# A change to a kernel

A Trainium2 kernel in raw Bass. Each change is traced through the code before it is run; then its result is given, and at the end why.

## The inputs

The reference program's inputs, by name, type and shape:

~~~text
x: float32 [1, 256, 1024]
ctx_4096: float32 [1, 4096, 1024]
L0_xattn_Wq: float32 [1536, 1024]
L0_xattn_Wk: float32 [384, 1024]
L0_xattn_Wv: float32 [384, 1024]
L0_xattn_Wo: float32 [1024, 1536]
L0_attn_w_q: float32 [1024, 1024]
L0_attn_w_k: float32 [1024, 1024]
L0_attn_w_v: float32 [1024, 1024]
L0_attn_w_out: float32 [1024, 1024]
L0_ffn_route_w: float32 [8, 1024]
L0_ffn_A: float32 [8, 16, 1024]
L0_ffn_Bw: float32 [8, 1024, 16]
L1_xattn_Wq: float32 [1024, 1024]
L1_xattn_Wk: float32 [1024, 256]
L1_xattn_Wv: float32 [1024, 256]
L1_xattn_Wo: float32 [1024, 1024]
L1_attn_Wq: float32 [1024, 1024]
L1_attn_Wk: float32 [1024, 256]
L1_attn_Wv: float32 [1024, 256]
L1_attn_Wo: float32 [1024, 1024]
L1_attn_cos: float32 [1024, 32]
L1_attn_sin: float32 [1024, 32]
L1_ffn_rmsnorm_weight: float32 [1024]
L1_ffn_Wg: float32 [2752, 1024]
L1_ffn_Wu: float32 [2752, 1024]
L1_ffn_Wd: float32 [1024, 2752]
~~~

## The kernel

This version passes the check below. Parts that the changes do not touch are left out, as marked.

~~~python
from contextlib import ExitStack
import numpy as np
import concourse.bass as bass
from concourse import mybir
F32 = mybir.dt.float32
F32R = mybir.dt.float32r
BF16 = mybir.dt.bfloat16
ALU = mybir.AluOpType
ACT = mybir.ActivationFunctionType
AX_X = mybir.AxisListType.X
P = 128
BANK = 512
ROUND = 12582912.0
QMAX = 127.0
class Signal:
    def __init__(self, semaphore):
        self.semaphore, self.value = semaphore, 0
    def after(self, instruction, step=1):
        instruction.then_inc(self.semaphore, step)
        self.value += step
        return (self, self.value)
class Feed:
    def __init__(self, queue, wait, buffers, signals, pieces, first=()):
        self.queue, self.wait, self.buffers, self.signals = queue, wait, buffers, signals
        self.pieces, self.loaded, self.taken = pieces, [], 0
        for _ in range(min(len(buffers), len(pieces))):
            self.load(first)
    def load(self, events):
        n = len(self.loaded)
        if n == len(self.pieces):
            return
        slot = n % len(self.buffers)
        self.wait(self.queue, *events)
        for destination, source in self.pieces[n](self.buffers[slot]):
            event = self.signals[slot].after(self.queue.dma_start(destination, source), 16)
        self.loaded.append(event)
    def take(self):
        n = self.taken
        self.taken += 1
        return self.buffers[n % len(self.buffers)], self.loaded[n]
    def release(self, *events):
        self.load(events)
def build(nc, a, out, stop=99):
    T = 256
    D = 1024
    CTX = 4096
    TT, KT = T // P, D // P
    waited = {}
    with ExitStack() as ctx:
        def signal(name):
            return Signal(ctx.enter_context(nc.semaphore(name)))
        def wait(engine, *events):
            for event in events:
                if event is None:
                    continue
                s, value = event
                if waited.get((id(engine), id(s)), 0) < value:
                    engine.wait_ge(s.semaphore, value)
                    waited[(id(engine), id(s))] = value
        pe, act, dve, pool, sp = nc.tensor, nc.scalar, nc.vector, nc.gpsimd, nc.sync
        pe_done, act_done, dve_done, pool_done = (signal(f"{n}_done") for n in ("pe", "act", "dve", "pool"))
        PE, ACTE, DVE, POOL = pe_done.after, act_done.after, dve_done.after, pool_done.after
        def so_far(engine_done):
            return (engine_done, engine_done.value)
        def sb(stack, name, shape, dtype=F32):
            return stack.enter_context(nc.sbuf_tensor(name, shape, dtype))
        psum = ctx.enter_context(nc.psum_tensor("psum", [P, 8, BANK], F32))
        bank_read = [None] * 8
# ... lines 69 to 75 left out
        FF = 2752
        FT = -(-FF // P)
        NQ = 2 * FT + KT
# ... lines 79 to 103 left out
        def take_stats(t, h):
            return DVE(dve.bn_stats(stats[:, t, h, :], x[:, t, h * BANK:(h + 1) * BANK]))
        def layernorm(xn, free=()):
            wait(dve, stats_ready, *free)
            for t in range(TT):
                e = DVE(dve.bn_aggr(moments[:, t, :], stats[:, t].rearrange("p h s -> p (h s)")))
            r, e = inverse_root(moments[:, :, 1], 1e-5, e)
            wait(dve, e)
            for t in range(TT):
                e = DVE(dve.tensor_scalar(xn[:, t, :], x[:, t, :], moments[:, t, 0:1], r[:, t:t + 1],
                                          ALU.subtract, ALU.mult))
            return e
# ... lines 116 to 135 left out
        def halve(src, high, low, ready, free=(), low_free=()):
            wait(act, *ready, *free)
            e_high = ACTE(act.activation(high, src, ACT.Copy))
            wait(dve, e_high, *free, *low_free)
            return e_high, DVE(dve.tensor_tensor(low, src, high.bitcast(F32), ALU.subtract))
        def turn_split(src, high, low, ready, banks, free=()):
            done = []
# ... lines 143 to 156 left out
            def __init__(self, tile, rows, k=P):
                self.tile, self.rows, self.k = tile, rows, k
            def ap(self, r, width):
                return self.tile[0:self.k, r * width:(r + 1) * width]
        class Panels:
            def __init__(self, feed, shapes):
                self.feed, self.shapes, self.n = feed, shapes, 0
            def take(self):
                tile, arrived = self.feed.take()
                rows, k = self.shapes[self.n]
                self.n += 1
                return Panel(tile, rows, k), arrived
            def release(self, *events):
                self.feed.release(*events)
        class Splitter:
            UNIT = 2
            def __init__(self, tiles, panels, count):
                self.tiles, self.panels, self.left = tiles, panels, count
                self.ready, self.read, self.n, self.taken = [], [None] * len(tiles), 0, 0
                self.panel, self.row = None, 0
            def ahead(self):
                if self.n < len(self.tiles) and self.taken == 0:
                    self.prepare()
            def prepare(self):
                if self.panel is None:
                    if not self.left:
                        return
                    self.left -= 1
                    (self.panel, self.arrived), self.row = self.panels.take(), 0
                k, at = self.panel.k, slice(self.row * BANK, (self.row + self.UNIT) * BANK)
                slot = self.n % len(self.tiles)
                high, low = (z[0:k, :] for z in self.tiles[slot])
                _, e = halve(self.panel.tile[0:k, at], high, low, [self.arrived], [self.read[slot]])
                self.ready.append((Panel(self.tiles[slot][0], self.UNIT, k), Panel(self.tiles[slot][1], self.UNIT, k), e))
                self.n += 1
                self.row += self.UNIT
# ... lines 193 to 195 left out
            def take(self):
                return self.ready.pop(0)
            def release(self, event):
                self.read[self.taken % len(self.tiles)] = event
                self.taken += 1
                self.prepare()
        def linear_split(stationary, splitter, halves, banks, consume, beside=None):
            for n in range(halves):
                own = [banks[(TT * n + t) % len(banks)] for t in range(TT)]
                wait(pe, *(bank_read[b] for b in own))
                k = 0
                while k < len(stationary):
                    w_high, w_low, arrived = splitter.take()
                    wait(pe, arrived)
                    for r in range(w_high.rows):
                        high, low, ready = stationary[k]
                        wait(pe, ready)
                        for t in range(TT):
                            o, ts = psum[:, own[t], :], slice(t * P, (t + 1) * P)
                            pe.matmul(o, high[:, ts], w_high.ap(r, BANK), start=k == 0, stop=False)
                            pe.matmul(o, high[:, ts], w_low.ap(r, BANK), start=False, stop=False)
                            mm = pe.matmul(o, low[:, ts], w_high.ap(r, BANK), start=False,
                                           stop=k == len(stationary) - 1)
                        k += 1
                    e = PE(mm)
                    if k < len(stationary):
                        splitter.release(e)
                        if beside and k in (4, 8):
                            beside.pop(0)()
                for t in range(TT):
                    bank_read[own[t]] = consume(n, t, psum[:, own[t], :], e)
                splitter.release(e)
                if beside and len(stationary) == 8:
                    beside.pop(0)()
        def linear(stationary, ready, panels, halves, banks, consume, width=BANK):
            wait(pe, *ready)
            for n in range(halves):
                own = [banks[(TT * n + t) % len(banks)] for t in range(TT)]
                wait(pe, *(bank_read[b] for b in own))
                k = 0
                while k < len(stationary):
                    w, arrived = panels.take()
                    wait(pe, arrived)
                    for r in range(w.rows):
                        for t in range(TT):
                            mm = pe.matmul(psum[:, own[t], 0:width], stationary[k][:, t * P:t * P + P],
                                           w.ap(r, width), start=k == 0, stop=k == len(stationary) - 1)
                        k += 1
                    e = PE(mm)
                    panels.release(e)
                for t in range(TT):
                    bank_read[own[t]] = consume(n, t, psum[:, own[t], 0:width], e)
        def add_to_x(n, t, product, event):
            nonlocal x_ready, stats_ready
            wait(dve, event)
            block = x[:, t, n * BANK:(n + 1) * BANK]
            x_ready = DVE(dve.tensor_tensor(block, product, block, ALU.add))
            read = x_ready
            wait(dve, x_ready)
            stats_ready = take_stats(t, n)
            return read
        def invert_row(rows, result, turned, few, ready):
            n = rows.shape[-1]
            wait(dve, ready)
            read = DVE(dve.transpose(turned, rows))
            wait(dve, read)
            wait(dve, DVE(dve.reciprocal(few, turned.rearrange("p (b j) -> p b j", j=32)[:, :, 0])))
            return read, DVE(dve.transpose(result, few.unsqueeze(2).broadcast_to([32, n // 32, 32])))
        H0, KV0, HD0 = 16, 4, 96
        G0 = H0 // KV0
        KV1, HD1 = 8, 32
        G1 = 4
        S0 = CTX + T
        CH = 256
        NCH = S0 // CH
        VW = P
        NS0 = S0 // P
        V1W = KV1 // 2 * 3 * HD1
        def scratch(name, shape, dtype):
            return nc.dram_tensor(name, shape, dtype, kind="Internal").ap()
# ... lines 276 to 282 left out
        attn0 = ExitStack()
        q_high = sb(attn0, "q_high", [HD0 + 1, H0 * T], F32R)
        q_low = sb(attn0, "q_low", [HD0 + 1, H0 * T], F32R)
        top0 = sb(attn0, "top0", [P, KV0 * G0 * TT, NCH])
        neg_top0 = sb(attn0, "neg_top0", [P, KV0 * G0 * TT])
        top_high = sb(attn0, "top_high", [32, P], F32R)
        top_low = sb(attn0, "top_low", [32, P], F32R)
        kv_spilled = []
        with ExitStack() as phase:
# ... lines 292 to 294 left out
            staged = [sb(phase, f"staged{i}", [P, 1280]) for i in range(4)]
            k_out = [[sb(phase, f"k_out{i}{p}", [P, 2, CH], F32R) for p in "hl"] for i in range(3)]
            v0_out = [[sb(phase, f"v0_out{i}{p}", [P, KV0, VW], F32R) for p in "hl"] for i in range(2)]
            v1_out = [sb(phase, f"v1_out{i}", [P, V1W]) for i in range(2)]
# ... lines 299 to 307 left out
            def q_piece(h):
                return lambda s: [(s[:, 0:KT * HD0], a["wq0"][h])]
            def w_piece(k):
                return lambda s: [(s[:], a["wkv"][k])]
            def c_piece(c, half):
                return lambda s: [(s[:, 0:4 * CH], a["ctxT"][c, :, half * 4 * CH:(half + 1) * 4 * CH])]
            order = []
            for i in range(KT):
                order += [q_piece(2 * i), q_piece(2 * i + 1), w_piece(i)]
                if i == KT - 3:
                    order += [c_piece(0, 0), c_piece(0, 1)]
            for c in range(1, CTX // CH):
                order += [c_piece(c, 0), c_piece(c, 1)]
            stage = Feed(sp, wait, staged, stage_in, order)
            with ExitStack() as early:
# ... lines 323 to 328 left out
                turned = turn(xn, xnT, normed, [0, 1, 2, 3])
            c_high = [sb(phase, f"c_high{i}", [P, KT, CH], F32R) for i in range(2)]
            c_low = [sb(phase, f"c_low{i}", [P, KT, CH], F32R) for i in range(2)]
            chunk_read = [None] * NCH
            def split_chunk(c):
                high, low = c_high[c % 2], c_low[c % 2]
                free = chunk_read[c - 2] if c >= 2 else None
                for half in range(2):
                    ks = slice(4 * half, 4 * half + 4)
                    if c < CTX // CH:
                        s, arrived = stage.take()
                        src = s[:, 0:4 * CH].rearrange("p (k n) -> p k n", k=4)
                    else:
                        src, arrived = xnT[:, ks, :], None
# ... lines 343 to 345 left out
                    e = DVE(dve.tensor_tensor(low[:, ks, :], src, high[:, ks, :].bitcast(F32), ALU.subtract))
                    if c < CTX // CH:
                        stage.release(e)
                return e
            queries = []
            for h in range(H0):
                b = 4 + h % 4
                w, arrived = stage.take()
                wait(pe, arrived, bank_read[b], *turned)
                for k in range(KT):
                    mm = pe.matmul(psum[0:HD0, b, 0:T], w[:, k * HD0:(k + 1) * HD0], xnT[:, k, :],
                                   start=k == 0, stop=k == KT - 1)
                e = PE(mm)
                stage.release(e)
                cols = slice(h * T, (h + 1) * T)
                wait(act, e)
                e_high = ACTE(act.activation(q_high[0:HD0, cols], psum[0:HD0, b, 0:T], ACT.Copy))
                wait(dve, e_high)
                bank_read[b] = DVE(dve.tensor_tensor(q_low[0:HD0, cols], psum[0:HD0, b, 0:T],
                                                     q_high[0:HD0, cols].bitcast(F32), ALU.subtract))
                queries.append(bank_read[b])
                if h % 2:
                    i = h // 2
                    w, arrived = stage.take()
                    wait(act, arrived)
                    e = ACTE(act.activation(w_high[:, i, :], w[:], ACT.Copy))
                    wait(dve, e)
                    weights_split = DVE(dve.tensor_tensor(w_low[:, i, :], w[:],
                                                          w_high[:, i, :].bitcast(F32), ALU.subtract))
                    stage.release(weights_split)
                    if i == KT - 3:
                        split = [split_chunk(0)]
            bank_turn = 0
            def next_bank():
                nonlocal bank_turn
                bank_turn += 1
                return (bank_turn - 1) % 8
            k_slot = v_slot = 0
            k_slot_free = [()] * 3
            for c in range(NCH):
                latents = c == NCH - 1
                if not latents:
                    split.append(split_chunk(c + 1))
                high, low = c_high[c % 2], c_low[c % 2]
                at = slice(c * CH, (c + 1) * CH)
                wait(pe, split[c], weights_split)
                pending = []
                def take_maxima(jobs):
                    for pair, slot, e_high in jobs:
                        wait(pe, e_high, *queries)
                        for j in range(2):
                            head = 2 * pair + j
                            for g in range(0, G0 * TT, 2):
                                b = next_bank()
                                wait(pe, bank_read[b])
                                for i in range(2):
                                    q0 = head * G0 * T + (g + i) * P
                                    mm = pe.matmul(psum[:, b, i * CH:(i + 1) * CH],
                                                   q_high[0:HD0, q0:q0 + P],
                                                   k_out[slot][0][0:HD0, j, :], start=True, stop=True)
                                e = PE(mm)
                                wait(dve, e)
                                r0 = head * G0 * TT + g
                                bank_read[b] = DVE(dve.tensor_reduce(
                                    top0[:, r0:r0 + 2, c], psum[:, b, :].rearrange("p (i n) -> p i n", i=2),
                                    AX_X, ALU.max))
                        k_slot_free[slot] = k_slot_free[slot] + (e,)
                for pair in range(2 if latents else 3):
                    tiles = (0, 1) if pair < 2 else (0,)
                    m = HD0 if latents else P
                    b = next_bank()
                    wait(pe, bank_read[b])
                    for j in tiles:
                        col = (2 * pair + j) * P
                        for k in range(KT):
                            o = psum[0:m, b, j * CH:(j + 1) * CH]
                            pe.matmul(o, w_high[:, k, col:col + m], high[:, k, :], start=k == 0, stop=False)
                            pe.matmul(o, w_high[:, k, col:col + m], low[:, k, :], start=False, stop=False)
                            mm = pe.matmul(o, w_low[:, k, col:col + m], high[:, k, :], start=False,
                                           stop=k == KT - 1)
                    e = PE(mm)
                    slot = k_slot % 3
                    k_slot += 1
                    n = len(tiles)
                    src = psum[0:m, b, 0:n * CH].rearrange("p (j n) -> p j n", j=n)
                    kh, kl = (k_out[slot][i][0:m, 0:n, :] for i in range(2))
                    wait(act, e, *k_slot_free[slot])
                    e_high = ACTE(act.activation(kh, src, ACT.Copy))
                    wait(dve, e_high, *k_slot_free[slot])
                    bank_read[b] = DVE(dve.tensor_tensor(kl, src, kh.bitcast(F32), ALU.subtract))
                    wait(sp, bank_read[b])
                    for part, k0d, k1d in ((0, k0_high, k1_high), (1, k0_low, k1_low)):
                        o = k_out[slot][part][:].bitcast(F32)
                        if pair < 2:
                            e = k_sent[slot].after(sp.dma_start(
                                k0d[2 * pair:2 * pair + 2, :, at].rearrange("h d n -> d h n"), o[0:HD0, :, :]), 16)
                            if not latents:
                                e = k_sent[slot].after(sp.dma_start(
                                    k1d[2 * pair * HD1:(2 * pair + 2) * HD1, at].rearrange(
                                        "(h d) n -> d h n", d=HD1), o[HD0:P, :, :]), 16)
                        else:
                            e = k_sent[slot].after(sp.dma_start(k1d[P:2 * P, at], o[:, 0, :]), 16)
                    k_slot_free[slot] = (e,)
                    if pending:
                        take_maxima(pending)
                        pending = []
                    if pair < 2:
                        pending = [(pair, slot, e_high)]
                take_maxima(pending)
                for s in range(CH // P):
                    ts = slice(s * P, (s + 1) * P)
                    b0, b1 = next_bank(), next_bank()
                    wait(pe, bank_read[b0], bank_read[b1])
                    outs = [(psum[:, b0, 0:KV0 * HD0], slice(640, 1024))]
                    if not latents:
                        outs.append((psum[:, b1, 0:KV1 * HD1], slice(1024, 1280)))
                    for k in range(KT):
                        for tokens, weights in ((high, w_high), (high, w_low), (low, w_high)):
                            for o, cols in outs:
                                mm = pe.matmul(o, tokens[:, k, ts], weights[:, k, cols],
                                               start=k == 0 and tokens is high and weights is w_high,
                                               stop=k == KT - 1 and tokens is low)
                    e = PE(mm)
                    if s == CH // P - 1:
                        chunk_read[c] = e
                    slot = v_slot % 2
                    v_slot += 1
                    row = c * (CH // P) + s
                    _, bank_read[b0] = halve(
                        outs[0][0].rearrange("p (h d) -> p h d", h=KV0), v0_out[slot][0][:, :, 0:HD0],
                        v0_out[slot][1][:, :, 0:HD0], [e], [ones_set, so_far(v0_sent[slot])])
                    wait(sp, bank_read[b0])
                    for part, v0d in enumerate((v0_high, v0_low)):
                        v0_sent[slot].after(sp.dma_start(v0d[:, :, row, :].rearrange("h p d -> p h d"),
                                                         v0_out[slot][part][:].bitcast(F32)), 16)
                    if not latents:
                        wait(dve, e, ones_set, (v1_sent[slot], v1_sent[slot].value))
                        bank_read[b1] = DVE(dve.tensor_copy(
                            v1_out[slot][:].rearrange("p (q b d) -> p q b d", b=3, d=HD1)[:, :, 0:3:2, :],
                            outs[1][0].rearrange("p (q b d) -> p q b d", b=2, d=HD1)))
                        wait(sp, bank_read[b1])
                        v1_sent[slot].after(sp.dma_start(v1_dram[:, row, :], v1_out[slot][:]), 16)
            kv_spilled = [(s, s.value) for s in (*k_sent, *v0_sent, *v1_sent)]
            wait(dve, bank_read[(bank_turn - 1) % 8], *bank_read)
            e = DVE(dve.tensor_reduce(neg_top0[:], top0[:], AX_X, ALU.max, negate=True))
            b = next_bank()
            wait(pe, e, bank_read[b])
            e = PE(pe.transpose(psum[0:32, b, 0:P], neg_top0[:], ident[:]))
            wait(act, e)
            e = ACTE(act.activation(top_high[:], psum[0:32, b, 0:P], ACT.Copy))
            wait(dve, e)
            bank_read[b] = DVE(dve.tensor_tensor(top_low[:], psum[0:32, b, 0:P], top_high[:].bitcast(F32),
                                                 ALU.subtract))
            wait(sp, bank_read[b], e)
            for q, top in ((q_high, top_high), (q_low, top_low)):
                tops_placed = small_dma.after(sp.dma_start(
                    q[HD0:HD0 + 1, :].bitcast(F32).rearrange("o (r n) -> o r n", n=P), top[:].bitcast(F32)), 16)
            last_of_b = [so_far(pe_done), so_far(act_done), so_far(dve_done), *kv_spilled]
        q_dram = scratch("q_dram", [2 * FT, P, KT * P], BF16)
        qd_dram = scratch("qd_dram", [KT, P, FT * P], BF16)
        ws_dram = scratch("ws_dram", [NQ, P], F32)
        q_spilled = [signal(f"q_spilled{i}") for i in range(2)]
        wf_in = [signal(f"wf_in{i}") for i in range(2)]
        class Quantiser:
            def __init__(self, stack, banks):
                self.rows = [sb(stack, f"wf_rows{i}", [P, FF]) for i in range(2)]
                self.ints = [sb(stack, f"wf_ints{i}", [P, FF], BF16) for i in range(2)]
                self.turned = [sb(stack, f"wf_turned{i}", [P, FT * P], BF16) for i in range(2)]
                self.top_first = sb(stack, "top_first", [P, 1])
                self.turned_read, self.ints_read = [None] * 2, [None] * 2
                self.banks, self.n, self.rounded, self.shifted = banks, 0, {}, {}
            def start(self, first):
                pieces = [self.piece(n) for n in range(NQ)]
                self.feed = Feed(sp, wait, self.rows, wf_in, pieces, first)
            def shape(self, n):
                if n < 2 * FT:
                    i = n % FT
                    return n // FT, i, min(P, FF - i * P), D
                return 2, n - 2 * FT, P, FF
            def piece(self, n):
                which, i, rows, cols = self.shape(n)
                return lambda tile: [(tile[0:rows, 0:cols], a[f"ffn_w{which}"][i * P:i * P + rows, :])]
            def reduce_first(self, n):
                _, _, rows, cols = self.shape(n)
                self.first_part = cols // 3 * 2
                w, arrived = self.feed.take()
                wait(dve, arrived)
                self.taken = w, DVE(dve.tensor_reduce(self.top_first[:], w[:, 0:self.first_part], AX_X, ALU.max,
                                                      apply_absolute_value=True))
            def quantise(self, n):
                which, _, rows, cols = self.shape(n)
                top, scale, inv = (z[0:rows, n:n + 1] for z in (w_top, w_scale, w_inverse))
                if which == 2:
                    w, e = self.taken
                    wait(dve, DVE(dve.tensor_reduce(top, w[:, self.first_part:cols], AX_X, ALU.max,
                                                    apply_absolute_value=True)), e)
                    wait(dve, DVE(dve.tensor_tensor(top, top, self.top_first[:], ALU.max)))
                    w = w[:, 0:cols]
                else:
                    w, arrived = self.feed.take()
                    w = w[0:rows, 0:cols]
                    wait(dve, arrived, scales_set)
                    wait(dve, DVE(dve.tensor_reduce(top, w, AX_X, ALU.max, apply_absolute_value=True)))
                wait(dve, DVE(dve.tensor_scalar(scale, top, 1.0 / QMAX, 1e-8, ALU.mult, ALU.max)))
                e = DVE(dve.reciprocal(inv, scale))
                wait(pool, e, so_far(pool_done))
                self.shifted[n] = (w, POOL(pool.tensor_scalar(w, w, inv, ROUND, ALU.mult, ALU.add)))
            def settle(self, n):
                _, _, rows, cols = self.shape(n)
                w, e = self.shifted.pop(n)
                wait(pool, e, self.ints_read[n % 2])
                self.rounded[n] = POOL(pool.tensor_scalar(self.ints[n % 2][0:rows, 0:cols], w, -ROUND, 1.0,
                                                          ALU.add, ALU.mult))
                self.feed.release(self.rounded[n])
            def turn(self, n, engine, blocks_from=0, blocks_to=None):
# ... lines 561 to 565 left out
                for b0 in range(blocks_from, last, 8):
# ... lines 567 to 574 left out
                    full = [k for k in some if cols - k * P >= P]
                    jobs = [(P, full[0], len(full))] if full else []
                    if len(full) < len(some):
                        jobs.append((cols % P, some[-1], 1))
                    for height, k0, count in jobs:
                        dst = out_tile[0:height, k0 * P:(k0 + count) * P].rearrange("p (k n) -> p k n", n=P)[:, :, 0:rows]
                        src = bank[0:height, k0 - b0:k0 - b0 + count, 0:rows]
# ... lines 582 to 602 left out
            def turn_last(self):
                if 0 <= self.n - 2 < NQ:
                    self.turn(self.n - 2, dve)
                if 0 <= self.n - 1 < NQ:
                    self.settle(self.n - 1)
# ... lines 608 to 630 left out
            def finished(self):
                return self.n > NQ + 1
        panel_stack = ExitStack()
        panel_tiles = [panel_stack.enter_context(nc.sbuf_tensor(f"panel{i}", [P, KT // 2 * BANK], F32, side="right"))
                       for i in range(3)]
        plan = []
        def panel(source, rows, width, k=P):
            plan.append((source, rows, width, k))
        def halved(name, rows=KT, k=P):
            for half in range(2):
                for first in range(0, rows, 4):
                    panel(a[name][half, :, first * BANK:(first + 4) * BANK], 4, BANK, k)
# ... lines 643 to 652 left out
        def panel_piece(source, rows, width, k):
            return lambda tile: [(tile[0:k, 0:rows * width], source)]
        def split_tiles(stack, name, slots):
            return [[stack.enter_context(nc.sbuf_tensor(f"{name}{i}{part}", [P, Splitter.UNIT * BANK], F32R,
                                                        side="right")) for part in "hl"] for i in range(slots)]
        split_stack = ExitStack()
        with ExitStack() as phase:
            SC = 512
# ... lines 661 to 663 left out
            value_low = [sb(phase, f"value_low{i}", [P, SC // P, VW], F32R) for i in range(4)]
            probs = [sb(phase, f"probs{i}", [P, G0 * T]) for i in range(2)]
            probs_high = [sb(phase, f"probs_high{i}", [P, G0 * T], F32R) for i in range(3)]
            probs_low = [sb(phase, f"probs_low{i}", [P, G0 * T], F32R) for i in range(3)]
            raw = sb(phase, "raw0", [HD0, G0 * T])
            sums = sb(phase, "sums0", [32, G0 * T])
            few = sb(phase, "few0", [32, G0 * T // 32])
            inverse = sb(phase, "inverse0", [HD0, G0 * T])
            kv_in = [signal(f"kv_in{i}") for i in range(4)]
            quantiser_stack = ExitStack()
# ... lines 674 to 678 left out
            def kv_piece(kv, first):
                n = min(SC, S0 - first)
                def dmas(slot):
                    high, low, v_high, v_low = slot
                    return [(high[0:HD0, 0:n].bitcast(F32), k0_high[kv, :, first:first + n]),
                            (low[:, 0:n].bitcast(F32), k0_low[kv, :, first:first + n]),
                            (v_high[:, 0:n // P, :].bitcast(F32), v0_high[kv, :, first // P:(first + n) // P, :]),
                            (v_low[:, 0:n // P, :].bitcast(F32), v0_low[kv, :, first // P:(first + n) // P, :])]
                return dmas
# ... lines 688 to 696 left out
            def scores(n):
# ... lines 698 to 703 left out
                for half in range(2):
                    b = 2 * (n % 2) + half
                    wait(pe, bank_read[b])
                    q = slice(kv * G0 * T + half * BANK, kv * G0 * T + (half + 1) * BANK)
                    pe.matmul(psum[:, b, :], high[:, at], q_high[:, q], start=True, stop=False)
                    pe.matmul(psum[:, b, :], high[:, at], q_low[:, q], start=False, stop=False)
                    mm = pe.matmul(psum[:, b, :], low[:, at], q_high[0:HD0, q], start=False, stop=True)
                e = PE(mm)
                both = psum[:, 2 * (n % 2):2 * (n % 2) + 2, :].rearrange("p b n -> p (b n)")
                wait(act, e, pv_done.get(n - 3), low_done.get(n - 2))
# ... lines 714 to 719 left out
            def weigh(n):
                kv, s = steps[n]
                wait(pe, low_done[n])
                v_high, v_low = (v[:, s % 4, :] for v in held.pop(n))
                for half in range(2):
                    wait(pe, bank_read[4 + half])
# ... lines 726 to 733 left out
                if s == NS0 - 1:
# ... lines 735 to 745 left out
                    e = DVE(dve.tensor_tensor(raw[:], raw[:], inverse[:], ALU.mult))
                    cols = slice(kv * G0 * T, (kv + 1) * G0 * T)
                    later.append((lambda cols=cols, e=e: halve(raw[:], q_high[0:HD0, cols], q_low[0:HD0, cols], [e])))
            normalised, halves_done, later = [None], [None, None], []
            splitter, outputs_split = None, []
            scores(0)
            scores(1)
            for n in range(len(steps)):
                if n + 2 < len(steps):
                    scores(n + 2)
                if later and steps[n][1] in (2, NS0 - 1):
                    _, normalised[0] = later.pop(0)()
                    outputs_split.append(normalised[0])
                weigh(n)
                quantiser.step(n)
                if splitter:
                    splitter.ahead()
                if quantiser.finished() and not splitter:
                        q_all_spilled = [(s, s.value) for s in q_spilled]
                        quantiser_stack.close()
                        wait(act, *quantiser.turned_read, *quantiser.ints_read)
                        splitter = Splitter(split_tiles(split_stack, "panel_ab", 4), panels, 8 + 16)
            _, attended = later.pop(0)()
            outputs_split.append(attended)
            last_of_c = [attended, pv_done[len(steps) - 1]]
# ... lines 771 to 776 left out
        def finish():
            wait(sp, x_ready)
            e = out_done.after(sp.dma_start(out.rearrange("a (t p) d -> p (a t) d", p=P), x[:]), 16)
            wait(sp, e)
# ... lines 781 to 783 left out
        class Causal:
            def __init__(self, name, heads, kv_heads, hd, scale, interleaved):
                self.name, self.heads, self.kv_heads, self.hd = name, heads, kv_heads, hd
                self.scale, self.interleaved = scale, interleaved
            def run(self, cos_dram, sin_dram, free, splitter, load_ahead=None):
                heads, kv_heads, hd = self.heads, self.kv_heads, self.hd
                per = P // hd
                KW = kv_heads * hd
                n_ = self.name
                with ExitStack() as phase:
# ... lines 794 to 820 left out
                    def halves(ap):
                        if self.interleaved:
                            v4 = ap.rearrange("p b (i two) -> p b i two", two=2)
                            return v4[:, :, :, 0], v4[:, :, :, 1]
                        return ap[:, :, 0:hd // 2], ap[:, :, hd // 2:hd]
# ... lines 826 to 845 left out
                    def take_q(n, t, product, event):
                        return rotate(q_rot[:, t, n * BANK:(n + 1) * BANK], product, t, event)
                    def take_k(n, t, product, event):
                        return rotate(k_rot[:, t, n * BANK:(n + 1) * BANK], product, t, event)
                    def take_v(n, t, product, event):
                        wait(act, event)
                        return ACTE(act.activation(v[:, t, n * BANK:(n + 1) * BANK], product, ACT.Copy))
                    def take_kv(n, t, product, event):
                        wait(act, event)
                        wait(dve, ACTE(act.activation(v[:, t, :], product[:, KW:2 * KW], ACT.Copy)))
                        return rotate(k_rot[:, t, :], product[:, 0:KW], t, event)
# ... lines 857 to 894 left out
                    PER = D // 4 // hd
                    def scores(h):
                        b = h % 4
                        block = h * kv_heads // heads * hd // P
                        wait(pe, bank_read[b], mask_ready, ident_ready, placed[h // per // 2], k_turned[block // 2])
                        pe.matmul(psum[:, b, 0:3 * P], ident_b[:], mask_b[:], start=True, stop=False,
                                  skip_group_check=True)
                        pe.matmul(psum[:, b, 0:P], qz[:, h, 0:P], kT[:, block, 0:P], start=False, stop=True,
                                  skip_group_check=True)
                        scored[h] = PE(pe.matmul(psum[:, b, P:3 * P], qz[:, h, P:T], kT[:, block, :],
                                                 start=False, stop=True, skip_group_check=True))
# ... lines 906 to 957 left out
                    def turn_quarter(quarter, event):
                        b = 6 + quarter % 2
                        wait(pe, event)
                        for j in range(2):
                            for t in range(TT):
                                k, c = 2 * quarter + j, (j * TT + t) * P
                                e = PE(pe.transpose(psum[:, b, c:c + P], o[:, t, k * P:k * P + P], ident[:]))
                        ks = slice(2 * quarter, 2 * quarter + 2)
                        _, bank_read[b] = halve(psum[:, b, :].rearrange("p (j n) -> p j n", j=2),
                                                oT_high[:, ks, :], oT_low[:, ks, :], [e])
                        return bank_read[b]
# ... lines 969 to 990 left out
        E_, R = 8, 16
        with ExitStack() as phase:
# ... lines 993 to 1004 left out
            def route(n, t, product, event):
                top, first = best[:, t, 0:1], best[:, t, 1:2]
                ranks, weights = chosen[:, t, 0, :], chosen[:, t, 1, :]
                wait(dve, event, rank_ready)
                wait(dve, DVE(dve.tensor_reduce(top, product[:, 0:E_], AX_X, ALU.max)))
                wait(dve, DVE(dve.scalar_tensor_tensor(out=ranks, in0=product[:, 0:E_], scalar=top, in1=rank[:],
                                                       op0=ALU.is_equal, op1=ALU.mult)))
                wait(dve, DVE(dve.tensor_reduce(first, ranks, AX_X, ALU.max)))
                wait(dve, DVE(dve.tensor_scalar(weights, ranks, first, top, ALU.is_equal, ALU.mult)))
                e = DVE(dve.tensor_tensor(hidden[:, t, :].rearrange("p (e r) -> p e r", r=R),
# ... lines 1015 to 1040 left out
        with ExitStack() as phase:
# ... lines 1042 to 1058 left out
            def k1_piece(kv):
                rows = slice(kv * HD1, (kv + 1) * HD1)
                return lambda k: [(k[0:HD1, :].bitcast(F32), k1_high[rows, :]),
                                  (k[HD1:2 * HD1, :].bitcast(F32), k1_high[rows, :]),
                                  (k[2 * HD1:3 * HD1, :].bitcast(F32), k1_low[rows, :])]
# ... lines 1064 to 1094 left out
            def maxima(kv, m):
                rows, chunk = divmod(m, NC1)
                k, arrived = max_jobs[kv]
                b = 6 + m % 2
                wait(pe, arrived, bank_read[b], *q1_ready[kv])
                e = PE(pe.matmul(psum[:, b, :], q_rows[0:3 * HD1, kv, rows * P:(rows + 1) * P],
                                 k[0:3 * HD1, chunk * BANK:(chunk + 1) * BANK], start=True, stop=True))
                wait(dve, e)
                bank_read[b] = DVE(dve.tensor_reduce(top1[:, rows, chunk:chunk + 1], psum[:, b, :], AX_X, ALU.max))
            tops_read = {}
            def place_maxima(kv):
                wait(dve, bank_read[6], bank_read[7], tops_read.get("pe"))
                tops_read["dve"] = DVE(dve.tensor_reduce(neg_top1[:], top1[:], AX_X, ALU.max, negate=True))
# ... lines 1108 to 1126 left out
            for n in range(2):
                both = [panels.take() for _ in range(2)]
                wait(pe, *(arrived for _, arrived in both))
                for c in range(4):
# ... lines 1131 to 1138 left out
                    for g in range(G1):
# ... lines 1140 to 1143 left out
                        e_high = ACTE(act.activation(high, src, ACT.Copy))
                        wait(dve, e_high)
                        bank_read[b] = DVE(dve.tensor_tensor(q_rows[HD1:2 * HD1, kv, cols], src,
                                                             high.bitcast(F32), ALU.subtract))
                    wait(pool, e_high, so_far(pool_done))
                    copied = POOL(pool.tensor_copy(q_rows[2 * HD1:3 * HD1, kv, :], q_rows[0:HD1, kv, :]))
                    q1_ready[kv] = (bank_read[b], copied)
# ... lines 1151 to 1195 left out
            def normalise1():
                kv, half, cols, vr, sr, e = later.pop(0)
                wait(dve, so_far(dve_done))
                _, e = invert_row(odd[sr, cols], inverse[vr, cols], sums[:], few[:], e)
                wait(dve, e)
                for g in (2 * half, 2 * half + 1):
                    c = slice(g * T, (g + 1) * T)
                    e = DVE(dve.tensor_tensor(inverse[vr, c], odd[vr, c], inverse[vr, c], ALU.mult))
                    unsplit.append((kv, half, g, vr, c, e))
            def split1():
                while rounded_outputs:
                    kv, half, rows, src, e = rounded_outputs.pop(0)
                    wait(dve, e)
                    weighed_kv[half] = outputs_split[kv] = DVE(dve.tensor_tensor(
                        oT_low[rows, kv, :], src, oT_high[rows, kv, :].bitcast(F32), ALU.subtract))
                while unsplit:
                    kv, half, g, vr, c, e = unsplit.pop(0)
                    rows = slice(g * HD1, (g + 1) * HD1)
                    wait(act, e)
                    e = ACTE(act.activation(oT_high[rows, kv, :], inverse[vr, c], ACT.Copy))
                    rounded_outputs.append((kv, half, rows, inverse[vr, c], e))
# ... lines 1217 to 1266 left out
            def dmas(tile):
                pairs = []
                for which in range(2):
                    at = which * FT + 4 * c
                    whole = n if 4 * c + n < FT else n - 1
                    pairs.append((tile[:, which, 0:whole * KT * P].rearrange("p (i m) -> p i m", i=whole),
                                  q_dram[at:at + whole].rearrange("i p m -> p i m")))
                    if whole < n:
                        rest = FF % P
                        view = lambda z: z.rearrange("p (k n) -> p k n", n=P)[:, :, 0:rest]
                        pairs.append((view(tile[:, which, whole * KT * P:n * KT * P]), view(q_dram[at + whole])))
                return pairs
# ... lines 1279 to 1303 left out
        with ExitStack() as phase:
# ... lines 1305 to 1324 left out
            def centre():
                wait(dve, gain_ready)
                for t in range(TT):
                    e = DVE(dve.scalar_tensor_tensor(out=xn[:, t, :], in0=x[:, t, :], scalar=moments[:, t, 0:1],
                                                     in1=gain[:], op0=ALU.subtract, op1=ALU.mult))
                    wait(dve, e)
                    e = DVE(dve.tensor_reduce(largest[:, t:t + 1], xn[:, t, :], AX_X, ALU.max,
                                              apply_absolute_value=True))
                wait(dve, e)
# ... lines 1334 to 1336 left out
            wait(dve, DVE(dve.tensor_tensor(largest, largest, root, ALU.mult)))
            wait(dve, DVE(dve.tensor_scalar(x_scale, largest, 1.0 / QMAX, 1e-8, ALU.mult, ALU.max)))
            wait(dve, DVE(dve.reciprocal(inverse, x_scale)))
            wait(dve, DVE(dve.tensor_tensor(x_factor, inverse, root, ALU.mult)))
# ... lines 1341 to 1398 left out
            def quantise_hidden(t):
                top, sc, inv = (act_scale[:, i, t:t + 1] for i in (4, 5, 6))
                wait(dve, mixed[t])
                wait(dve, DVE(dve.tensor_reduce(top, hid_top[:, t, :], AX_X, ALU.max)))
                wait(dve, DVE(dve.tensor_scalar(sc, top, 1.0 / QMAX, 1e-8, ALU.mult, ALU.max)))
                wait(dve, DVE(dve.reciprocal(inv, sc)))
                for first in range(0, FT, 8):
                    at = slice(first * P, min(FF, (first + 8) * P))
                    e = DVE(dve.tensor_scalar(hid[:, t, at], hid[:, t, at], inv, ROUND, ALU.mult, ALU.add))
                    wait(act, e)
                    hid_ready[t, first] = ACTE(act.activation(hid_i[t][:, at], hid[:, t, at], ACT.Copy, bias=-ROUND))
# ... lines 1410 to 1458 left out
def program(nc, a, out, stop=99):
    build(nc, a, out, stop)
def layouts(i):
    c = np.ascontiguousarray
    P_, KT = 128, 8
    def tiled(w, width):
        k, n = w.shape
        return c(w.reshape(k // P_, P_, n // width, width).transpose(2, 1, 0, 3).reshape(n // width, P_, -1))
# ... lines 1467 to 1491 left out
    a["rank"] = np.tile(np.arange(8, 0, -1, dtype=f), (P_, 1))
# ... lines 1493 to 1496 left out
def kernel(**inputs):
    from concourse import bacc
    from concourse.bass_utils import run_bass_kernel_spmd
    arrays = {f"in_{n}_dram": np.ascontiguousarray(v)
              for n, v in layouts({n: np.asarray(v) for n, v in inputs.items()}).items()}
    nc = bacc.Bacc("TRN2", target_bir_lowering=False, num_devices=1)
    a = {n[3:-5]: nc.dram_tensor(n, v.shape, mybir.dt.from_np(v.dtype), kind="ExternalInput").ap()
         for n, v in arrays.items()}
    out = nc.dram_tensor("out_0_dram", (1, 256, 1024), F32, kind="ExternalOutput").ap()
    program(nc, a, out)
    result = run_bass_kernel_spmd(nc, [arrays], core_ids=[0])
    return result.results[0]["out_0_dram"]
~~~

## The check

Each version is built for the chip and then run in the instruction-level simulator with its race detector on. The run must end, and the outputs must be finite and agree with the reference within bounds. A version can fail by a data race, a semaphore race, a deadlock, NaN or inf, wrong values, a read of memory that it has not written, or a refusal by the build. The simulator fills memory that was never written with NaN and refuses most reads of bytes that still belong to an earlier tile.

## Change 1, to the kernel above

~~~diff
--- before.py
+++ after.py
@@ -390,26 +390,22 @@
                 at = slice(c * CH, (c + 1) * CH)
                 wait(pe, split[c], weights_split)
                 pending = []
-                def take_maxima(jobs):
-                    for pair, slot, e_high in jobs:
-                        wait(pe, e_high, *queries)
-                        for j in range(2):
-                            head = 2 * pair + j
-                            for g in range(0, G0 * TT, 2):
-                                b = next_bank()
-                                wait(pe, bank_read[b])
-                                for i in range(2):
-                                    q0 = head * G0 * T + (g + i) * P
-                                    mm = pe.matmul(psum[:, b, i * CH:(i + 1) * CH],
-                                                   q_high[0:HD0, q0:q0 + P],
-                                                   k_out[slot][0][0:HD0, j, :], start=True, stop=True)
-                                e = PE(mm)
-                                wait(dve, e)
-                                r0 = head * G0 * TT + g
-                                bank_read[b] = DVE(dve.tensor_reduce(
-                                    top0[:, r0:r0 + 2, c], psum[:, b, :].rearrange("p (i n) -> p i n", i=2),
-                                    AX_X, ALU.max))
-                        k_slot_free[slot] = k_slot_free[slot] + (e,)
+                def take_maximum():
+                    if not pending:
+                        return
+                    head, g, slot, e_high = pending.pop(0)
+                    b = next_bank()
+                    wait(pe, e_high, *queries, bank_read[b])
+                    for i in range(2):
+                        q0 = head * G0 * T + (g + i) * P
+                        mm = pe.matmul(psum[:, b, i * CH:(i + 1) * CH], q_high[0:HD0, q0:q0 + P],
+                                       k_out[slot][0][0:HD0, head % 2, :], start=True, stop=True)
+                    e = PE(mm)
+                    k_slot_free[slot] = k_slot_free[slot] + (e,)
+                    wait(dve, e)
+                    r0 = head * G0 * TT + g
+                    bank_read[b] = DVE(dve.tensor_reduce(
+                        top0[:, r0:r0 + 2, c], psum[:, b, :].rearrange("p (i n) -> p i n", i=2), AX_X, ALU.max))
                 for pair in range(2 if latents else 3):
                     tiles = (0, 1) if pair < 2 else (0,)
                     m = HD0 if latents else P
@@ -423,6 +419,8 @@
                             pe.matmul(o, w_high[:, k, col:col + m], low[:, k, :], start=False, stop=False)
                             mm = pe.matmul(o, w_low[:, k, col:col + m], high[:, k, :], start=False,
                                            stop=k == KT - 1)
+                            if k % (2 * len(tiles)) == 1:
+                                take_maximum()
                     e = PE(mm)
                     slot = k_slot % 3
                     k_slot += 1
@@ -446,12 +444,8 @@
                         else:
                             e = k_sent[slot].after(sp.dma_start(k1d[P:2 * P, at], o[:, 0, :]), 16)
                     k_slot_free[slot] = (e,)
-                    if pending:
-                        take_maxima(pending)
-                        pending = []
                     if pair < 2:
-                        pending = [(pair, slot, e_high)]
-                take_maxima(pending)
+                        pending += [(2 * pair + j, g, slot, e_high) for j in range(2) for g in range(0, G0 * TT, 2)]
                 for s in range(CH // P):
                     ts = slice(s * P, (s + 1) * P)
                     b0, b1 = next_bank(), next_bank()
@@ -465,6 +459,8 @@
                                 mm = pe.matmul(o, tokens[:, k, ts], weights[:, k, cols],
                                                start=k == 0 and tokens is high and weights is w_high,
                                                stop=k == KT - 1 and tokens is low)
+                        if k % 2:
+                            take_maximum()
                     e = PE(mm)
                     if s == CH // P - 1:
                         chunk_read[c] = e
@@ -485,6 +481,8 @@
                             outs[1][0].rearrange("p (q b d) -> p q b d", b=2, d=HD1)))
                         wait(sp, bank_read[b1])
                         v1_sent[slot].after(sp.dma_start(v1_dram[:, row, :], v1_out[slot][:]), 16)
+                while pending:
+                    take_maximum()
             kv_spilled = [(s, s.value) for s in (*k_sent, *v0_sent, *v1_sent)]
             wait(dve, bank_read[(bank_turn - 1) % 8], *bank_read)
             e = DVE(dve.tensor_reduce(neg_top0[:], top0[:], AX_X, ALU.max, negate=True))
~~~

### Trace

1. The diff, hunk by hunk.
 - Hunk 1 replaces `take_maxima(jobs)` by `take_maximum()`. It pops one `(head, g, slot, e_high)`, takes one PSUM bank from `next_bank()`, issues two matmuls and `PE(mm)`, extends `k_slot_free[slot]`, and issues one DVE reduction into `top0[:, r0:r0 + 2, c]`.
 - Hunk 2 calls it inside the K projection's loops over `j` and `k`, when `k % (2 * len(tiles)) == 1`, ahead of the outer `e = PE(mm)`.
 - Hunk 3 removes the batch calls, and `pending` becomes a queue of 8 entries per pair.
 - Hunk 4 calls it in the V loop over `k` when `k % 2`, also ahead of `e = PE(mm)`.
 - Hunk 5 drains `pending` at the end of the chunk.

2. Job counts. `G0 * TT` is 4 * 2 = 8, so `range(0, 8, 2)` gives 4 values, times 2 for `j`: 8 jobs a pair. In an ordinary chunk, pair 0 finds an empty queue and takes none. Pair 1 has `tiles = (0, 1)`, so the test is `k % 4 == 1`, met at k = 1 and 5 for each `j`: 4 takes. Pair 2 has `tiles = (0,)`, the test is `k % 2 == 1`, met at k = 1, 3, 5, 7: 4 takes. Each of the two V passes takes 4 more. The total is 16 = 2 * 8, so nothing remains. In the last chunk there is no pair 2: 4 + 8 = 12 taken, and `while pending: take_maximum()` takes the other 4. Each `top0` column gets its writer.

3. Names. Does the helper clobber the caller's `b`, `slot`, `e` or `mm`? All are assigned inside `take_maximum` without `nonlocal`, so they are locals of the helper. The projection's `b` and `mm` survive. `pending`, `c`, `k_slot_free` and `bank_read` are only read or mutated, and `c` has its current value because every call is inside its own chunk. The old index `j` becomes `head % 2`, and `head = 2 * pair + j` makes it equal.

4. Banks. Could a take land in the bank of the open projection group? For chunk 0, `bank_turn` starts at 0: pair 0 uses bank 0; pair 1 uses 1 and its takes 2, 3, 4, 5; pair 2 uses 6 and its takes 7, 0, 1, 2. In a V pass `b0, b1` are followed by four takes on the next four banks. At most six consecutive banks of eight are involved, so an open group's bank is never handed out. The Trainium skill's PSUM page says a `first_mm` clears only its own bank on the quadrants written, so the takes' `start=True` leaves the projection's bits alone. The reuse in pair 2 of bank 2 waits on `bank_read[2]`, set by the first take of pair 1. This part closes.

5. Operand slot. Could `k_out[slot]` be overwritten before its jobs read it? An ordinary chunk uses slots 0, 1, 2 for its three pairs, and its jobs are all emitted before the next chunk writes slot 0. `wait(act, e, *k_slot_free[slot])` and the matching DVE wait hold the DMA event and the takes' PE events. Those also sit behind the next projection's own `e`, a later PE count. The assignment `k_slot_free[slot] = (e,)` precedes the queueing of that slot's jobs, so it does not erase their events.

6. Deadlock. Can a take wait for something emitted later? `e_high`, `queries` and `bank_read[b]` are events of instructions already put on their queues, so those waits form no cycle.

7. Semaphore numbering. `Signal.after` executes `instruction.then_inc(self.semaphore, step)` and then `self.value += step`. The value returned is numbered by the order of the `after` calls. It matches the hardware's count only if the instructions that receive increments stand on the queue in that same order. Is that so everywhere now? The inner `PE(mm)` always marks the latest matmul. The outer `PE(mm)` marks the last projection matmul, and after this change that may no longer be the latest PE instruction.

8. Pair 1, by hand. The last take is at j = 1, k = 5. Projection matmuls for k = 6 and 7 follow, and the outer `mm` is from k = 7. Its queue position is after the take. Calling V the PE count at the start of chunk 0: pair 0 gets V+1, pair 1's takes V+2 to V+5, its projection V+6. The order agrees.

9. Pair 2, by hand. The takes at k = 1, 3, 5 get V+7, V+8, V+9, each followed by projection matmuls. At k = 7 the queue receives the three projection matmuls, the last bound to the outer `mm`, without an increment yet. Then `take_maximum()` runs. The queue is not empty: 4 + 8 = 12 jobs entered pair 2 and 3 are gone. It issues two matmuls into bank 2, and its `PE(mm)` returns V+10. Only then does the outer `e = PE(mm)` attach an increment to the earlier projection matmul and return V+11.

10. What the chip counts. On the PE queue the projection matmul comes first. The Trainium skill's TensorE page states that MATMULs start and complete in program order, so the tenth increment comes from the projection matmul and the eleventh from the take. The numbers are swapped: V+10, which the helper treats as "the maximum's scores are written", is reached when the projection matmul ends.

11. Who relies on V+10. In the helper, `wait(dve, e)` is a wait for V+10, followed by `dve.tensor_reduce(... psum[:, b, :] ...)` on bank 2. Does another wait cover it? The DVE's preceding work is the reduction of V+9, which does not depend on the two later matmuls. The next DVE wait on V+11's consequences, `wait(dve, e_high, ...)` for `kl`, is emitted after this reduction. So nothing orders the reduction's read of bank 2 after the two matmuls that write it. The PSUM page makes a TensorE write beside a VectorE read of one bank and quadrant a collision.

12. The other side of the swap. `wait(act, e, ...)` for `kh` uses V+11, which comes after the take's matmuls and so also after the projection. That one merely waits longer.

13. The V pass. With `k % 2` met at k = 7, the take follows the final `mm` of that pass and precedes `e = PE(mm)`. The same swap occurs in both passes of each ordinary chunk. The fault therefore recurs on every schedule; it is not confined to a boundary trip.

14. Category. Is it a semaphore race instead? All `pe_done` increments come from one in-order engine, and which increment meets V+10 is fixed. The wait is deterministic but names the wrong producer. What stays unordered is the access to bank 2. Stale contents there would be finite, from the take of pair 1 in the same bank, so NaN is not the expected first sign. The maxima only shift a softmax, so the values might even agree; the race detector sees the fault regardless.

15. Weighing. Job counts, banks, slots and names close. The numbering at k = 7 of pair 2 in chunk 0 does not close, and it is met first. The forecast is a data race between the DVE reduction and the PE matmuls on a PSUM bank.

Verdict before the run: it fails with a data race (chance of passing: 4 in 100).

### Result

The version failed with a data race.

~~~text
PsumBankConflict: PSUM bank conflict (core 0): DVE READ(psum) and the earlier PE WRITE(psum) both use PSUM bank 2, partitions 0-31, and nothing orders them: the earlier instruction is PE instruction #280 and engine DVE is only synchronized with PE instructions through #278.
Prior Instruction I-615 :  PE Matmult out=[dt.float32@psum_set+1280:[[4096, 128], [1, 256]]] in=[dt.float32r@k_out0h_set+256:[[512, 96], [1, 256]], dt.float32r@q_high_set+1920:[[4096, 96], [1, 128]]] start_tensor_calc=True stop_tensor_calc=True tile_size=(128, 128) tile_position=(0, 0)  update:S[pe_done]++1
Current Instruction I-617 : DVE TensorReduce wait:S[pe_done]>=42 out=[dt.float32@top0_set+238:[[544, 128], [17, 2]]] in=[dt.float32@psum_set+1024:[[4096, 128], [256, 2], [1, 256]]] op=AluOpType.max axis=AxisListType.X  update:S[dve_done]++1
~~~

## Trying a fix

Steps 9 to 11 found this fault: with V = 32, `S[pe_done]>=42` is V+10, met by projection matmul #278, while take matmul #280 still writes bank 2 for DVE reduction I-617. Step 13 found the same slip in V. Each take must precede its iteration's matmuls.

~~~diff
--- before.py
+++ after.py
@@ -415,4 +415,6 @@
                         col = (2 * pair + j) * P
                         for k in range(KT):
+                            if k % (2 * len(tiles)) == 1:
+                                take_maximum()
                             o = psum[0:m, b, j * CH:(j + 1) * CH]
                             pe.matmul(o, w_high[:, k, col:col + m], high[:, k, :], start=k == 0, stop=False)
@@ -420,6 +422,4 @@
                             mm = pe.matmul(o, w_low[:, k, col:col + m], high[:, k, :], start=False,
                                            stop=k == KT - 1)
-                            if k % (2 * len(tiles)) == 1:
-                                take_maximum()
                     e = PE(mm)
                     slot = k_slot % 3
@@ -455,4 +455,6 @@
                         outs.append((psum[:, b1, 0:KV1 * HD1], slice(1024, 1280)))
                     for k in range(KT):
+                        if k % 2:
+                            take_maximum()
                         for tokens, weights in ((high, w_high), (high, w_low), (low, w_high)):
                             for o, cols in outs:
@@ -460,6 +462,4 @@
                                                start=k == 0 and tokens is high and weights is w_high,
                                                stop=k == KT - 1 and tokens is low)
-                        if k % 2:
-                            take_maximum()
                     e = PE(mm)
                     if s == CH // P - 1:
~~~

Every take now attaches its increment before that iteration's projection or value matmuls are queued, so the outer `PE(mm)` always marks the newest PE matmul and the count follows queue order. The number of takes, their bank sequence and the final drain stay as traced. The waits of a take still name only events already queued, so no cycle arises. The remaining risk is a second fault in a later chunk or phase that this early stop hid; it looks small. Chance of passing: 93 in 100.

The patched version passed the check.

The patched version passed, with both loops mended together and no run testing either hunk alone; it was not run on a chip. The patch cures the numbering and keeps the takes interleaved, each now ahead of its iteration's matmuls. In the forecast, "Every take now attaches its increment before that iteration's projection or value matmuls" is too wide: the 4 takes drained by `while pending:` in the last chunk have no such iteration. "Each take must precede its iteration's matmuls" is stricter than the fault needs: only the takes at k = 7 of pair 2 and of the V passes stood between the last matmul and the outer `PE(mm)` that marks it.

## Why change 1 failed

The rule comes from the code: `after` returns `self.value` in the order of the calls, so a count names its instruction only if the marked instructions stand on the queue in that order. Before the change, `take_maxima` ran outside the projection and value loops, after the projection's own `PE(mm)`, and each `PE(mm)` marked the newest matmul.

A chip is exposed too: the Trainium skill's PSUM page says that such an overlap raises `PSUM_COLLISION` and mostly returns wrong data. Not run on a chip.

The trace in hindsight. The forecast was right, by the right cause. Steps 9 to 11 decided it, down to the take at k = 7 of pair 2, bank 2 and the reduction left unordered behind it.

Recounted, these hold: 4 + 4 + 8 = 16 takes in an ordinary chunk, 12 plus 4 drained in the last, and banks 7, 0, 1, 2 for the takes of pair 2.

Step 14's remark that the values "might even agree" was a guess, and no run shows it. The result settles its other doubt: the checker reports a bank conflict. The V-loop swap of step 13 follows from the code but was not reported. It also holds for both V passes of the last chunk, which step 13 does not count. The patched version has neither swap.

To carry over. When work with its own completion increment is interleaved into a loop whose last instruction is marked after the loop, check on the final trip that the interleaved work comes before the instruction to be marked, or that this instruction is marked before the interleaved work is, since the counter numbers events by call order.
